# A change to a kernel

A Trainium2 kernel in raw Bass. Each change is traced through the code before it is run; then its result is given, and at the end why.

## The inputs

From the reference program:

~~~python
kernel_name = 'mk_flamingo_gated_d1_seqx_r4_7771a1'
~~~

The reference program's inputs, by name, type and shape:

~~~text
x: float32 [4, 1024, 256]
ctx_1024: float32 [4, 154, 256]
g_xattn: float32 [1]
g_ffn: float32 [1]
L0_xattn_Wq: float32 [256, 256]
L0_xattn_bq: float32 [256]
L0_xattn_Wk: float32 [256, 256]
L0_xattn_bk: float32 [256]
L0_xattn_Wv: float32 [256, 256]
L0_xattn_bv: float32 [256]
L0_xattn_Wo: float32 [256, 256]
L0_xattn_bo: float32 [256]
L0_ffn_w_fc: float32 [1024, 256]
L0_ffn_b_fc: float32 [1024]
L0_ffn_w_proj: float32 [256, 1024]
L0_ffn_b_proj: float32 [256]
~~~

## The kernel

This version passes the check below. Parts that the changes do not touch are left out, as marked.

~~~python
from contextlib import ExitStack
import concourse.bass as bass
from concourse import mybir
ALU = mybir.AluOpType
ACT = mybir.ActivationFunctionType
AX = mybir.AxisListType
F32 = mybir.dt.float32
BF16 = mybir.dt.bfloat16
I16 = mybir.dt.int16
I32 = mybir.dt.int32
P = 128
EXPONENT = 0x7F800000
TINY = 2.0 ** -123
STEP = 2.0 ** -3
INVERSE = 254 << 7
PAIR = 2
MASKED = -1.0e11
EPS = 1e-5
def build(nc, x, ctx_in, g_xattn, g_ffn, Wq, bq, Wk, bk, Wv, bv, Wo, bo, w_fc, b_fc, w_proj, b_proj, out):
    B, S, D = x.shape
    CTX = ctx_in.shape[1]
    HID = w_fc.shape[0]
    BLK = 32
    HEADS, DH = 16, 16
    KC = D // P
    XB, HB = D // BLK, HID // BLK
    HC = HID // P
    T = S // P
    GT = 4
    NG = T // GT
    HALF = HID // 2
    HG = HEADS // 4
    VG = 4 * DH
    RB = -(-CTX // 32)
    ROWS = RB * 32
    R1 = CTX - P
    FIRST = S - CTX
    U = P - R1
    assert KC == 2 and NG == 2 and HC == 8 and HG == 4 and FIRST == (T - 2) * P + U
    UNITS = [(rb, list(range(HG))) for rb in range(RB - 1)] + [(RB - 1, [0, 1]), (RB - 1, [2, 3])]
    NU = len(UNITS)
    KEYS = [min(32 * (rb + 1), CTX) for rb, _ in UNITS]
    SCORES = [(rb, par) for rb in range(RB) for par in range(2)]
    NS = len(SCORES)
    BKEYS = [min(32 * (rb + 1), CTX) for rb in range(RB)]
    def prob_at(rb, hg):
        return HG * sum(BKEYS[:rb]) + hg * BKEYS[rb]
    with ExitStack() as stack:
        def sb(name, shape, dt=F32):
            return stack.enter_context(nc.sbuf_tensor(name, shape, dt))
        def ps(name, shape, dt=F32):
            return stack.enter_context(nc.psum_tensor(name, shape, dt))
        def sem(name):
            return stack.enter_context(nc.semaphore(name))
        ident_b = sb("ident_b", [P, P], BF16)
# ... lines 56 to 81 left out
        wfcT = sb("wfcT", [P, KC, HID], BF16)
# ... lines 83 to 115 left out
        xn = sb("xn", [P, GT, D])
        x_amax = sb("x_amax", [P, GT, XB])
        x_exp = sb("x_exp", [P, GT, XB])
        x_step, x_inv = sb("x_step", [P, GT, XB], BF16), sb("x_inv", [P, GT, XB], BF16)
        xq = sb("xq", [P, GT, D], BF16)
        xqi = sb("xqi", [P, GT, D], I16)
        xqT = sb("xqT", [P, GT, KC, P], BF16)
        h = sb("h", [P, 4, HID])
        h_amax = sb("h_amax", [P, 4, HB])
        h_exp = sb("h_exp", [P, 4, HB])
        h_step, h_inv = sb("h_step", [P, 4, HB], BF16), sb("h_inv", [P, 4, HB], BF16)
        hq = sb("hq", [P, 4, HID], BF16)
        hqi = sb("hqi", [P, 4, HID], I16)
        hqT = sb("hqT", [P, 2, HC, P], BF16)
        fc_ps = [ps(f"fc_ps{i}", [P, HALF]) for i in range(2)]
        hT_ps = ps("hT_ps", [P, HC, P], BF16)
        y_ps = ps("y_ps", [P, 512])
        xT_ps = ps("xT_ps", [P, HC, P], BF16)
# ... lines 134 to 148 left out
        w_amax_done, w_exp_done, w_step_done, w_rounded, wq_done, wT_tr, wT_sb = (
            sem(n) for n in ("w_amax_done", "w_exp_done", "w_step_done", "w_rounded", "wq_done", "wT_tr", "wT_sb"))
# ... lines 151 to 155 left out
        score_mm, max_done, probs_done, pT_tr, pT_sb, pv_mm, rden_done, mrden_done, outs_done, oT_mm, oT_sb = (
            sem(n) for n in ("score_mm", "max_done", "probs_done", "pT_tr", "pT_sb", "pv_mm", "rden_done",
                             "mrden_done", "outs_done", "oT_mm", "oT_sb"))
        resa_mm, resa_done = sem("resa_mm"), sem("resa_done")
        x1_done, bn_done, mv_done, rstd_step, rstd_done, xn_done = (
            sem(n) for n in ("x1_done", "bn_done", "mv_done", "rstd_step", "rstd_done", "xn_done"))
        x_amax_done, x_exp_done, x_step_done, x_rounded, xq_done, xT_tr, xT_sb = (
            sem(n) for n in ("x_amax_done", "x_exp_done", "x_step_done", "x_rounded", "xq_done", "xT_tr", "xT_sb"))
        fc_mm, gelu_done, h_amax_done, h_exp_done, h_step_done, h_rounded, hq_done, hT_tr, hT_sb, y_mm = (
            sem(n) for n in ("fc_mm", "gelu_done", "h_amax_done", "h_exp_done", "h_step_done", "h_rounded",
                             "hq_done", "hT_tr", "hT_sb", "y_mm"))
        y_free = sem("y_free")
        x_groups = x.rearrange("b (g n p) d -> (b g) p n d", p=P, g=NG)
        out_groups = out.rearrange("b (g n p) d -> (b g) p n d", p=P, g=NG)
        def group_of(view, b, g):
            return view[bass.ds(NG * b + g, 1), :, :, :].rearrange("o p n d -> (o p) n d")
        def batch_rows(view, b, first, n):
            return view[bass.ds(b, 1), first:first + n, :].rearrange("o s d -> (o s) d")
        block = stack.enter_context(nc.Block())
        @block.sync
        def _(sp):
            def load_attention(b):
                sp.wait_ge(rowsn_done, b)
                sp.wait_ge(ctxT_tr, b)
                sp.dma_start(rows0[:, :], batch_rows(x, b, FIRST, P)).then_inc(rows_in, 16)
                sp.dma_start(rows1[:, :], batch_rows(x, b, FIRST + P, R1)).then_inc(rows_in, 16)
                sp.dma_start(ctx0[:, :], batch_rows(ctx_in, b, 0, P)).then_inc(ctx_rows_in, 16)
                sp.dma_start(ctx1[:, :], batch_rows(ctx_in, b, P, R1)).then_inc(ctx_rows_in, 16)
            def load_x(b, g, later):
                if later:
                    sp.wait_ge(x1_done, NG * (b - 1) + g + 1)
                sp.dma_start(xin[:, g, :, :], group_of(x_groups, b, g)).then_inc(x_in[g], 16)
            def store(b, g):
                sp.wait_ge(y_free, 1 + T * b + GT * (g + 1))
                sp.dma_start(group_of(out_groups, b, g), result[:, g, :, :]).then_inc(stored[g], 16)
            sp.dma_start(rows0[:, :], batch_rows(x, 0, FIRST, P)).then_inc(rows_in, 16)
            sp.dma_start(rows1[:, :], batch_rows(x, 0, FIRST + P, R1)).then_inc(rows_in, 16)
            sp.dma_start(wk_sb[:, :, :], Wk.rearrange("(c p) n -> p c n", p=P)).then_inc(wk_in, 16)
            sp.dma_start(wq_sb[:, :, :], Wq.rearrange("(c p) n -> p c n", p=P)).then_inc(wq_in, 16)
            sp.dma_start(bv_rows[:, :], bv[None, :].broadcast_to([P, D])).then_inc(bv_in, 16)
            sp.dma_start(wv_sb[:, :, :], Wv.rearrange("(c p) n -> p c n", p=P)).then_inc(wv_in, 16)
            sp.dma_start(bo_rows[:, :], bo[None, :].broadcast_to([P, D])).then_inc(bo_in, 16)
            sp.dma_start(wproj_raw[:, :, :], w_proj.rearrange("(c p) k -> p c k", p=P)).then_inc(wproj_in, 16)
            sp.wait_ge(bias_zeroed, 1)
            sp.dma_start(bias_row[0:65:32, 0:HID], b_fc[None, :].broadcast_to([3, HID])).then_inc(bias_in, 16)
            sp.dma_start(bias_row[0:65:32, HID:HID + D], b_proj[None, :].broadcast_to([3, D])).then_inc(bias_in, 16)
            sp.dma_start(wo_sb[:, :, :], Wo.rearrange("(c p) n -> p c n", p=P)).then_inc(wo_in, 16)
            load_x(0, 0, False)
            load_x(0, 1, False)
            load_attention(1)
            with sp.Fori(0, B - 2) as b:
                for g in range(NG):
                    load_x(b + 1, g, True)
                store(b, 0)
                load_attention(b + 2)
                store(b, 1)
            for g in range(NG):
                load_x(B - 1, g, True)
            for b in (B - 2, B - 1):
                for g in range(NG):
                    store(b, g)
            for g in range(NG):
                sp.wait_ge(stored[g], 16 * B + 16)
        @block.gpsimd
        def _(pool):
            nc.gpsimd.memset(a_mv[:, :, :], 0.0).then_inc(a_mv_zeroed, 1)
            for a in (ident_f, ident_b, first_causal):
# ... lines 223 to 289 left out
        def _(pe):
            mm, tr = nc.tensor.matmul, nc.tensor.transpose
            def turn_ctx(b):
                pe.wait_ge(ctx_rows_in, 32 * b + 32)
                if isinstance(b, int) and b == 0:
                    pe.wait_ge(const_done, 2)
                for c in range(KC):
                    tr(att_c[:, c * CTX:c * CTX + P], ctx0[:, c * P:(c + 1) * P], ident_f[:, :])
                    i = tr(att_c[:, c * CTX + P:(c + 1) * CTX], ctx1[:, c * P:(c + 1) * P], ident_f[0:R1, 0:R1])
                i.then_inc(ctxT_tr, 1)
            def turn_rows(b):
                pe.wait_ge(rowsn_done, b + 1)
                for c in range(KC):
                    tr(att_b[:, c * ROWS:c * ROWS + P], rowsn0[:, c * P:(c + 1) * P], ident_f[:, :])
                    i = tr(att_b[:, c * ROWS + P:c * ROWS + CTX], rowsn1[:, c * P:(c + 1) * P], ident_f[0:R1, 0:R1])
                i.then_inc(rowsT_tr, 1)
            def project_k(b):
                pe.wait_ge(ctxT_sb, b + 1)
                if isinstance(b, int) and b == 0:
                    pe.wait_ge(wk_in, 16)
                else:
                    pe.wait_ge(resa_done, b)
                for c in range(KC):
                    for k in range(KC):
                        i = mm(att_a[:, c * CTX:(c + 1) * CTX], wk_sb[:, k, c * P:(c + 1) * P], ctxT[:, k, :],
                               start=(k == 0), stop=(k == KC - 1))
                i.then_inc(k_mm, 1)
            def project_q(b):
                if isinstance(b, int) and b == 0:
                    pe.wait_ge(wq_in, 16)
                pe.wait_ge(rowsT_sb, b + 1)
                for c in range(KC):
                    for k in range(KC):
                        i = mm(att_b[:, c * ROWS:(c + 1) * ROWS], wq_sb[:, k, c * P:(c + 1) * P], rowsT[:, k, :],
                               start=(k == 0), stop=(k == KC - 1))
                i.then_inc(q_mm, 1)
            def project_v(b):
                if isinstance(b, int) and b == 0:
                    pe.wait_ge(wv_in, 16)
                pe.wait_ge(kT_sb, b + 1)
                for k in range(KC):
                    mm(att_a[:, 0:D], ctxT[:, k, 0:P], wv_sb[:, k, :], start=(k == 0), stop=(k == KC - 1))
                for k in range(KC):
                    i = mm(att_a[0:R1, D:2 * D], ctxT[:, k, P:CTX], wv_sb[:, k, :], start=(k == 0),
                           stop=(k == KC - 1))
                i.then_inc(v_mm, 1)
            def mean_values(b):
                pe.wait_ge(qT_sb, b + 1)
                pe.wait_ge(v_sb, b + 1)
                for hg in range(HG):
                    mean = att_b[64 * (hg % 2):64 * (hg % 2) + 64, hg // 2:hg // 2 + 1]
                    mm(mean, v0[:, hg, 0:VG], inv_ctx[:, :], start=True, stop=False)
                    i = mm(mean, v1[:, hg, 0:VG], inv_ctx[0:R1, :], start=False, stop=True)
                i.then_inc(mean_mm, 1)
            def project_mean(b):
                if isinstance(b, int) and b == 0:
                    pe.wait_ge(wo_in, 16)
                pe.wait_ge(mean_sb, b + 1)
                for c in range(KC):
                    i = mm(att_a[:, 0:D], attT[:, c, 0:P], wo_sb[:, c, :], start=(c == 0), stop=(c == KC - 1))
                i.then_inc(resm_mm, 1)
            def scores(b, s):
                rb, par = SCORES[s]
                n, keys, bank = NS * b + s, BKEYS[rb], score_ps[s % 3]
                if s == 0:
                    if isinstance(b, int) and b == 0:
                        pe.wait_ge(masks_done, 1)
                    pe.wait_ge(resm_done, b + 1)
                if s == 1:
                    pe.wait_ge(mean_sb, b + 1)
                if s >= 3:
                    pe.wait_ge(probs_done, n - 2)
                part = slice(64 * par, 64 * par + 64)
                w = keys - 32 * rb
                for i in range(2):
                    mm(bank[:, i * keys:(i + 1) * keys], qdiag[part, i, rb, :, :], kT[part, i, 0:keys],
                       start=True, stop=False)
                    last = mm(bank[:, i * keys + 32 * rb:(i + 1) * keys], ident_b[:, :], causal[:, 0:w],
                              start=False, stop=True)
                last.then_inc(score_mm, 1)
            def turn_probs(b, u):
                rb, gs = UNITS[u]
                n, keys = NU * b + u, KEYS[u]
                if u == 0:
                    pe.wait_ge(probs_done, NS * b + NS)
                else:
                    pe.wait_ge(pT_sb, n)
                for i, hg in enumerate(gs):
                    at = prob_at(rb, hg)
                    turn = mm if i == 0 and keys == 64 else tr
                    last = turn(att_a[0:min(keys, P), i * P:(i + 1) * P], probs[:, at:at + min(keys, P)],
                                ident_f[:, :])
                    if keys > P:
                        last = tr(att_a[0:keys - P, (2 + i) * P:(3 + i) * P], probs[:, at + P:at + keys],
                                  ident_f[:, :])
                last.then_inc(pT_tr, 1)
            def weigh_values(b, u):
                rb, gs = UNITS[u]
                n, keys = NU * b + u, KEYS[u]
                pe.wait_ge(pT_sb, n + 1)
                for i, hg in enumerate(gs):
                    k = min(keys, P)
                    last = mm(att_b[:, i * (VG + 1):(i + 1) * (VG + 1)], probsT[0:k, i, :], v0[0:k, hg, :],
                              start=True, stop=(keys <= P))
                    if keys > P:
                        last = mm(att_b[:, i * (VG + 1):(i + 1) * (VG + 1)], probsT[0:keys - P, 2 + i, :],
                                  v1[:, hg, :], start=False, stop=True)
                last.then_inc(pv_mm, 1)
            def turn_outs(b, u):
                rb, gs = UNITS[u]
                pe.wait_ge(outs_done, NU * b + u + 1)
                if u >= 1:
                    pe.wait_ge(oT_sb, NU * b + u)
                for i, hg in enumerate(gs):
                    part = slice(64 * (hg % 2), 64 * (hg % 2) + 64)
                    last = mm(att_c[part, 32 * (hg // 2):32 * (hg // 2) + 32], outs[:, i, :, :], fold[:, :],
                              start=True, stop=True)
                last.then_inc(oT_mm, 1)
            def project_attention(b):
                pe.wait_ge(oT_sb, NU * b + NU)
                for t in range(2):
                    first = R1 + P * t
                    for c in range(KC):
                        last = mm(att_a[:, t * D:(t + 1) * D], attT[:, c, first:first + P], wo_sb[:, c, :],
                                  start=(c == 0), stop=(c == KC - 1))
                last.then_inc(resa_mm, 1)
            def turn_x(b, g):
                if isinstance(b, int) and b == 0 and g == 0:
                    pe.wait_ge(wT_sb, 2)
                pe.wait_ge(xq_done, NG * b + g + 1)
                for t in range(GT):
                    for c in range(KC):
                        last = tr(xT_ps[:, KC * t + c, :], xq[:, t, c * P:(c + 1) * P], ident_b[:, :])
                last.then_inc(xT_tr, 1)
            def fc(b, t, first):
                n = T * b + t
                if first and t == 0:
                    pe.wait_ge(wT_sb, 4)
                    pe.wait_ge(bias3_done, 3)
                if t % GT == 0:
                    pe.wait_ge(xT_sb, NG * b + t // GT + 1)
                for s in range(2):
                    if not (first and t == 0):
                        pe.wait_ge(gelu_done, 2 * n - 1 + s)
                    cols = slice(s * HALF, (s + 1) * HALF)
                    mm(fc_ps[s][:, :], ones_b[:, :], bias3[:, cols], start=True, stop=False)
                    for c in range(KC):
                        last = mm(fc_ps[s][:, :], xqT[:, t % GT, c, :], wfcT[:, c, cols], start=False,
                                  stop=(c == KC - 1))
                    last.then_inc(fc_mm, 1)
            def turn_h(b, t):
                pe.wait_ge(hq_done, T * b + t + 1)
                for c in range(HC):
                    last = tr(hT_ps[:, c, :], hq[:, t % 4, c * P:(c + 1) * P], ident_b[:, :])
                last.then_inc(hT_tr, 1)
            def proj(b, t):
                n = T * b + t
                pe.wait_ge(y_free, n + 1)
                mm(y_ps[:, 0:D], ones_b[:, :], bias3[:, HID:HID + D], start=True, stop=False)
                pe.wait_ge(hT_sb, n + 1)
                for c in range(HC):
                    last = mm(y_ps[:, 0:D], hqT[:, t % 2, c, :], wprojT[:, c, :], start=False, stop=(c == HC - 1))
                last.then_inc(y_mm, 1)
            def body(b):
                fc(b, 2, False); project_attention(b); fc(b, 3, False); turn_h(b, 0); turn_ctx(b + 1)
                proj(b, 0); turn_rows(b + 1); project_k(b + 1); turn_h(b, 1); project_q(b + 1)
                project_v(b + 1); proj(b, 1); turn_x(b, 1); mean_values(b + 1); fc(b, 4, False)
                project_mean(b + 1); turn_h(b, 2); fc(b, 5, False); proj(b, 2); turn_h(b, 3)
                scores(b + 1, 0); fc(b, 6, False); scores(b + 1, 1); scores(b + 1, 2); proj(b, 3)
                scores(b + 1, 3); scores(b + 1, 4); scores(b + 1, 5); turn_h(b, 4); scores(b + 1, 6)
                scores(b + 1, 7); scores(b + 1, 8); scores(b + 1, 9); fc(b, 7, False); turn_probs(b + 1, 0)
                weigh_values(b + 1, 0); proj(b, 4); turn_probs(b + 1, 1); turn_outs(b + 1, 0)
                weigh_values(b + 1, 1); turn_probs(b + 1, 2); turn_h(b, 5); turn_outs(b + 1, 1)
                weigh_values(b + 1, 2); proj(b, 5); turn_h(b, 6); turn_probs(b + 1, 3); turn_x(b + 1, 0)
                turn_outs(b + 1, 2); weigh_values(b + 1, 3); turn_probs(b + 1, 4); fc(b + 1, 0, False)
                turn_outs(b + 1, 3); weigh_values(b + 1, 4); proj(b, 6); turn_probs(b + 1, 5)
                fc(b + 1, 1, False); turn_h(b, 7); turn_outs(b + 1, 4); weigh_values(b + 1, 5); proj(b, 7)
                turn_outs(b + 1, 5)
            def last_body(b):
                project_attention(b); turn_h(b, 0); fc(b, 2, False); proj(b, 0); turn_h(b, 1)
                fc(b, 3, False); turn_x(b, 1); proj(b, 1); fc(b, 4, False); fc(b, 5, False); turn_h(b, 2)
                fc(b, 6, False); proj(b, 2); turn_h(b, 3); fc(b, 7, False); proj(b, 3); turn_h(b, 4)
                proj(b, 4); turn_h(b, 5); proj(b, 5); turn_h(b, 6); proj(b, 6); turn_h(b, 7); proj(b, 7)
            def turn_weight(k):
                pe.wait_ge(wq_done, k // 2 + 1)
                for c in range(HC):
                    last = tr(w_ps[k][:, c, :], (hq[:, c // 4, (c % 4) * D + k * P:(c % 4) * D + (k + 1) * P] if k < 2
                                                 else hq[:, k, c * P:(c + 1) * P]), ident_b[:, :])
                last.then_inc(wT_tr, 1)
            turn_ctx(0); project_k(0); turn_rows(0); project_q(0); project_v(0); mean_values(0)
            project_mean(0); scores(0, 0); scores(0, 1); scores(0, 2); scores(0, 3); turn_weight(0)
            scores(0, 4); scores(0, 5); scores(0, 6); turn_weight(1); scores(0, 7); scores(0, 8)
            scores(0, 9); turn_probs(0, 0); weigh_values(0, 0); turn_probs(0, 1); turn_weight(2)
            turn_outs(0, 0); weigh_values(0, 1); turn_x(0, 0); turn_probs(0, 2); turn_outs(0, 1)
            turn_weight(3); weigh_values(0, 2); turn_probs(0, 3); fc(0, 0, True); turn_outs(0, 2)
            weigh_values(0, 3); turn_probs(0, 4); turn_outs(0, 3); weigh_values(0, 4); turn_probs(0, 5)
            fc(0, 1, True); turn_outs(0, 4); weigh_values(0, 5); turn_outs(0, 5)
            with pe.Fori(0, B - 1) as b:
                body(b)
            last_body(B - 1)
        @block.scalar
        def _(act):
            run = nc.scalar.activation
            def norm_rows(b):
                act.wait_ge(rows_in, 32 * b + 32)
                act.wait_ge(a_rstd_done, b + 1)
                run(rowsn0[:, :], rows0[:, :], ACT.Identity, bias=a_shift[:, 0:1], scale=a_rstd[:, 0:1])
                run(rowsn1[:, :], rows1[:, :], ACT.Identity, bias=a_shift[0:R1, 1:2], scale=a_rstd[0:R1, 1:2])\
                    .then_inc(rowsn_done, 1)
            def copy_ctxT(b):
                act.wait_ge(ctxT_tr, b + 1)
                run(ctxT[:, :, :], att_c[:, 0:KC * CTX], ACT.Copy).then_inc(ctxT_sb, 1)
            def copy_kT(b):
                if isinstance(b, int) and b == 0:
                    act.wait_ge(bkq_in, 32)
                act.wait_ge(k_mm, b + 1)
                for c in range(KC):
                    last = run(kT[:, c, :], att_a[:, c * CTX:(c + 1) * CTX], ACT.Identity, bias=bk_sb[:, c:c + 1])
                last.then_inc(kT_sb, 1)
            def copy_rowsT(b):
                if isinstance(b, int) and b == 0:
                    act.wait_ge(zeroed, 12)
                act.wait_ge(rowsT_tr, b + 1)
                run(rowsT[:, :, 0:CTX], att_b[:, 0:KC * ROWS].rearrange("p (c r) -> p c r", c=KC)[:, :, 0:CTX],
                    ACT.Copy).then_inc(rowsT_sb, 1)
            def spread_q(b):
                if isinstance(b, int) and b == 0:
                    act.wait_ge(masks_done, 2)
                act.wait_ge(q_mm, b + 1)
                for c in range(KC):
                    for j in range(4):
                        last = run(qdiag[:, c, :, j, :], att_b[:, c * ROWS:(c + 1) * ROWS].rearrange(
                            "p (n r) -> p n r", r=32), ACT.Identity, bias=bq_spread[:, c, j:j + 1],
                            scale=query_mask[:, j:j + 1])
                last.then_inc(qT_sb, 1)
            def spread_mean(b):
                act.wait_ge(mean_mm, b + 1)
                run(attT[:, :, 0:P], att_b[:, 0:KC, None].broadcast_to([P, KC, P]), ACT.Copy).then_inc(mean_sb, 1)
            def exp_scores(b, s):
                rb, par = SCORES[s]
                keys = BKEYS[rb]
                act.wait_ge(max_done, NS * b + s + 1)
                for i in range(2):
                    at = prob_at(rb, 2 * i + par)
                    last = run(probs[:, at:at + keys], score_ps[s % 3][:, i * keys:(i + 1) * keys], ACT.Exp,
                               bias=neg_max[:, rb, par, i:i + 1])
                last.then_inc(probs_done, 1)
            def copy_probsT(b, u):
                gs, keys = UNITS[u][1], KEYS[u]
                act.wait_ge(pT_tr, NU * b + u + 1)
                w, k = len(gs) * P, min(keys, P)
                last = run(probsT[0:k, 0:len(gs), :], att_a[0:k, 0:w], ACT.Copy)
                if keys > P:
                    last = run(probsT[0:keys - P, 2:4, :], att_a[0:keys - P, 2 * P:4 * P], ACT.Copy)
                last.then_inc(pT_sb, 1)
            def norm_x(b, g):
                act.wait_ge(rstd_done, NG * b + g + 1)
                for t in range(GT):
                    last = run(xn[:, t, :].rearrange("p (n w k) -> p n k w", w=BLK, k=PAIR),
                               xt[:, g, t, :].rearrange("p (n k w) -> p n k w", w=BLK, k=PAIR), ACT.Identity,
                               bias=shift[:, t:t + 1], scale=rstd[:, t:t + 1])
                last.then_inc(xn_done, 1)
            def copy_xT(b, g):
                act.wait_ge(xT_tr, NG * b + g + 1)
                run(xqT[:, :, :, :], xT_ps[:, :, :], ACT.Copy).then_inc(xT_sb, 1)
            def gelu(b, t):
                n = T * b + t
                for s in range(2):
                    act.wait_ge(fc_mm, 2 * n + s + 1)
                    run(h[:, t % 4, s * HALF:(s + 1) * HALF], fc_ps[s][:, :], ACT.Gelu).then_inc(gelu_done, 1)
            def copy_hT(b, t):
                act.wait_ge(hT_tr, T * b + t + 1)
                run(hqT[:, t % 2, :, :], hT_ps[:, :, :], ACT.Copy).then_inc(hT_sb, 1)
            def body(b):
                gelu(b, 2); copy_hT(b, 0); copy_ctxT(b + 1); gelu(b, 3); norm_rows(b + 1); norm_x(b, 1)
                copy_rowsT(b + 1); copy_hT(b, 1); copy_kT(b + 1); spread_q(b + 1); copy_xT(b, 1)
                spread_mean(b + 1); gelu(b, 4); copy_hT(b, 2); gelu(b, 5); copy_hT(b, 3); gelu(b, 6)
                exp_scores(b + 1, 0); exp_scores(b + 1, 1); exp_scores(b + 1, 2); exp_scores(b + 1, 3)
                exp_scores(b + 1, 4); exp_scores(b + 1, 5); exp_scores(b + 1, 6); exp_scores(b + 1, 7)
                copy_hT(b, 4); exp_scores(b + 1, 8); exp_scores(b + 1, 9); copy_probsT(b + 1, 0)
                norm_x(b + 1, 0); copy_probsT(b + 1, 1); copy_probsT(b + 1, 2); copy_hT(b, 5); gelu(b, 7)
                copy_probsT(b + 1, 3); copy_xT(b + 1, 0); copy_hT(b, 6); copy_probsT(b + 1, 4)
                gelu(b + 1, 0); copy_probsT(b + 1, 5); copy_hT(b, 7); gelu(b + 1, 1)
            def last_body(b):
                gelu(b, 2); copy_hT(b, 0); norm_x(b, 1); gelu(b, 3); copy_hT(b, 1); copy_xT(b, 1)
                gelu(b, 4); gelu(b, 5); copy_hT(b, 2); gelu(b, 6); copy_hT(b, 3); gelu(b, 7); copy_hT(b, 4)
                copy_hT(b, 5); copy_hT(b, 6); copy_hT(b, 7)
            act.dma_start(ctx0[:, :], batch_rows(ctx_in, 0, 0, P)).then_inc(ctx_rows_in, 16)
            act.dma_start(ctx1[:, :], batch_rows(ctx_in, 0, P, R1)).then_inc(ctx_rows_in, 16)
            as_cols = "(c p) -> p c"
            for a, source in ((bk_sb, bk), (bq_sb, bq)):
                act.dma_start(a[:, :], source.rearrange(as_cols, p=P), allow_slow_non_contiguous=True)\
                    .then_inc(bkq_in, 16)
            act.dma_start(wfc_raw[:, :, :], w_fc.rearrange("(c p) d -> p c d", p=P)).then_inc(wfc_in, 16)
            def first_bias_part():
                act.wait_ge(bias_in, 32)
                run(bias3[:, 0:HID].rearrange("a (n w k) -> a n k w", w=BLK, k=PAIR),
                    bias_row[:, 0:HID].rearrange("a (n k w) -> a n k w", w=BLK, k=PAIR), ACT.Copy)
                run(bias3[:, HID:HID + D], bias_row[:, HID:HID + D], ACT.Copy).then_inc(bias3_done, 1)
            def second_bias_part():
                act.wait_ge(bias_split, 1)
                run(bias3[32:33, :], bias_rest[32:33, :], ACT.Copy).then_inc(bias3_done, 1)
            def tanh_gates():
                act.wait_ge(gates_in, 32)
                run(tanh_g[:, :], gates[:, :], ACT.Tanh).then_inc(tanh_done, 1)
            def copy_weight(k):
                act.wait_ge(wT_tr, k + 1)
                if k < 2:
                    run(wfcT[:, k, :].rearrange("p (n w k) -> p n k w", w=BLK, k=PAIR),
                        w_ps[k].rearrange("p c (n k w) -> p (c n) k w", w=BLK, k=PAIR), ACT.Copy).then_inc(wT_sb, 1)
                else:
                    run(wprojT[:, :, (k - 2) * P:(k - 1) * P], w_ps[k], ACT.Copy).then_inc(wT_sb, 1)
            copy_ctxT(0); norm_rows(0); copy_kT(0); copy_rowsT(0); spread_q(0); tanh_gates(); spread_mean(0)
            exp_scores(0, 0); first_bias_part(); exp_scores(0, 1); exp_scores(0, 2); copy_weight(0)
            exp_scores(0, 3); norm_x(0, 0); exp_scores(0, 4); exp_scores(0, 5); exp_scores(0, 6)
            exp_scores(0, 7); exp_scores(0, 8); exp_scores(0, 9); second_bias_part(); copy_probsT(0, 0)
            copy_probsT(0, 1); copy_weight(1); copy_weight(2); copy_probsT(0, 2); copy_xT(0, 0)
            copy_weight(3); copy_probsT(0, 3); gelu(0, 0); copy_probsT(0, 4); copy_probsT(0, 5); gelu(0, 1)
            with act.Fori(0, B - 1) as b:
                body(b)
            last_body(B - 1)
        @block.vector
        def _(dve):
            tt, ts, red = nc.vector.tensor_tensor, nc.vector.tensor_scalar, nc.vector.tensor_reduce
            def paired(a):
                return a.rearrange("p t (n w k) -> p (t n) w k", w=BLK, k=PAIR)
            def over_block(magic):
                pairs = magic.rearrange("p t (n o k) -> p (t n) o k", o=1, k=PAIR)
                return pairs.broadcast_to([P, pairs.shape[1], BLK, PAIR])
# ... lines 619 to 633 left out
            def mean_residual(b, later):
# ... lines 635 to 637 left out
                if later:
                    dve.wait_ge(x1_done, NG * b)
                nc.vector.scalar_tensor_tensor(out=res_mean[:, :], in0=att_a[:, 0:D], scalar=tanh_g[:, 0:1],
                                               in1=gated_bo[:, :], op0=ALU.mult, op1=ALU.add).then_inc(resm_done, 1)
            def max_scores(b, s):
                rb, par = SCORES[s]
                keys = BKEYS[rb]
                dve.wait_ge(score_mm, NS * b + s + 1)
                red(neg_max[:, rb, par, :], score_ps[s % 3][:, 0:2 * keys].rearrange("p (g k) -> p g k", k=keys),
                    AX.X, ALU.max, negate=True).then_inc(max_done, 1)
            def weigh_outs(b, u):
                gs = len(UNITS[u][1])
# ... lines 650 to 667 left out
            def att_residual(b):
                dve.wait_ge(x1_done, NG * b + 2)
                dve.wait_ge(resa_mm, b + 1)
                nc.vector.scalar_tensor_tensor(out=xt[:, 1, 2:4, :], in0=att_a[:, :].rearrange("p (t d) -> p t d", t=2),
# ... lines 672 to 684 left out
            def quant_x_max(b, g):
                n = NG * b + g
                dve.wait_ge(xn_done, n + 1)
                red(x_amax[:, :, :].rearrange("p t (n k) -> p (t n) k", k=PAIR),
                    xn[:, :, :].rearrange("p t (n w k) -> p (t n) k w", w=BLK, k=PAIR), AX.X, ALU.max,
                    apply_absolute_value=True).then_inc(x_amax_done, 1)
            def quant_x_exp(b, g):
                n = NG * b + g
                dve.wait_ge(x_amax_done, n + 1)
                ts(x_exp[:, :, :].bitcast(I32), x_amax[:, :, :].bitcast(I32), EXPONENT, None, ALU.bitwise_and)\
                    .then_inc(x_exp_done, 1)
            def quant_x_step(b, g):
                n = NG * b + g
                dve.wait_ge(x_exp_done, n + 1)
                ts(x_step[:, :, :], x_exp[:, :, :], TINY, STEP, ALU.max, ALU.mult).then_inc(x_step_done, 1)
                dve.wait_ge(x_step_done, 2 * n + 1)
                ts(x_inv[:, :, :].bitcast(I16), x_step[:, :, :].bitcast(I16), -1, INVERSE, ALU.mult, ALU.add)\
                    .then_inc(x_step_done, 1)
            def quant_x_round(b, g):
                n = NG * b + g
                dve.wait_ge(x_step_done, 2 * n + 2)
                tt(paired(xqi[:, :, :]), paired(xn[:, :, :]), over_block(x_inv[:, :, :]), ALU.mult).then_inc(x_rounded, 1)
            def quant_x_scale(b, g):
                n = NG * b + g
                dve.wait_ge(x_rounded, n + 1)
                tt(paired(xq[:, :, :]), paired(xqi[:, :, :]), over_block(x_step[:, :, :]), ALU.mult)\
                    .then_inc(xq_done, 1)
            def quant_h_max(b, t):
                n = T * b + t
                dve.wait_ge(gelu_done, 2 * n + 2)
                red(h_amax[:, t % 4, :].rearrange("p (n k) -> p n k", k=PAIR),
                    h[:, t % 4, :].rearrange("p (n w k) -> p n k w", w=BLK, k=PAIR), AX.X, ALU.max,
                    apply_absolute_value=True).then_inc(h_amax_done, 1)
            def quant_h_exp(b, t):
                n = T * b + t
                dve.wait_ge(h_amax_done, n + 1)
                ts(h_exp[:, t % 4, :].bitcast(I32), h_amax[:, t % 4, :].bitcast(I32), EXPONENT, None, ALU.bitwise_and)\
                    .then_inc(h_exp_done, 1)
            def quant_h_step(b, t):
                n = T * b + t
                dve.wait_ge(h_exp_done, n + 1)
                ts(h_step[:, t % 4, :], h_exp[:, t % 4, :], TINY, STEP, ALU.max, ALU.mult)\
                    .then_inc(h_step_done, 1)
                dve.wait_ge(h_step_done, 2 * n + 1)
                ts(h_inv[:, t % 4, :].bitcast(I16), h_step[:, t % 4, :].bitcast(I16), -1, INVERSE, ALU.mult, ALU.add)\
                    .then_inc(h_step_done, 1)
            def quant_h_round(b, t):
                n = T * b + t
                dve.wait_ge(h_step_done, 2 * n + 2)
                tt(paired(hqi[:, t % 4:t % 4 + 1, :]), paired(h[:, t % 4:t % 4 + 1, :]),
                   over_block(h_inv[:, t % 4:t % 4 + 1, :]), ALU.mult).then_inc(h_rounded, 1)
            def quant_h_scale(b, t):
                n = T * b + t
                dve.wait_ge(h_rounded, n + 1)
                tt(paired(hq[:, t % 4:t % 4 + 1, :]), paired(hqi[:, t % 4:t % 4 + 1, :]),
                   over_block(h_step[:, t % 4:t % 4 + 1, :]), ALU.mult).then_inc(hq_done, 1)
            def add_y(b, t):
                g = t // GT
                if t % GT == 0:
                    dve.wait_ge(stored[g], 16 * b + 16)
                dve.wait_ge(y_mm, T * b + t + 1)
                nc.vector.scalar_tensor_tensor(out=result[:, g, t % GT, :], in0=y_ps[:, 0:D], scalar=tanh_g[:, 1:2],
                                               in1=xt[:, g, t % GT, :], op0=ALU.mult, op1=ALU.add)\
                    .then_inc(y_free, 1)
# ... lines 749 to 770 left out
            def last_body(b):
                quant_h_max(b, 1); quant_h_exp(b, 1); att_residual(b); quant_h_step(b, 1); stats_x(b, 1)
                quant_h_round(b, 1); quant_h_max(b, 2); quant_h_scale(b, 1); add_y(b, 0); quant_x_max(b, 1)
                quant_h_exp(b, 2); quant_x_exp(b, 1); quant_x_step(b, 1); quant_x_round(b, 1)
                quant_h_step(b, 2); quant_x_scale(b, 1); quant_h_max(b, 3); quant_h_round(b, 2)
                quant_h_exp(b, 3); add_y(b, 1); quant_h_step(b, 3); quant_h_scale(b, 2)
                quant_h_round(b, 3); quant_h_max(b, 4); quant_h_scale(b, 3); quant_h_exp(b, 4)
                quant_h_max(b, 5); quant_h_step(b, 4); quant_h_exp(b, 5); quant_h_round(b, 4)
                quant_h_max(b, 6); quant_h_scale(b, 4); add_y(b, 2); quant_h_step(b, 5)
                quant_h_exp(b, 6); quant_h_max(b, 7); quant_h_round(b, 5); add_y(b, 3); quant_h_step(b, 6)
                quant_h_exp(b, 7); quant_h_scale(b, 5); quant_h_round(b, 6); quant_h_step(b, 7)
                add_y(b, 4); quant_h_scale(b, 6); quant_h_round(b, 7); add_y(b, 5); quant_h_scale(b, 7)
                add_y(b, 6); add_y(b, 7)
            def quant_w_max(i):
                dve.wait_ge(*((wfc_in, 16), (wproj_in, 16))[i])
                red(w_amax[:, i, :], w_raw[i].rearrange("p c (k w) -> p (c k) w", w=BLK), AX.X, ALU.max,
                    apply_absolute_value=True).then_inc(w_amax_done, 1)
            def quant_w_exp(i):
                dve.wait_ge(w_amax_done, i + 1)
                ts(w_exp[:, i, :].bitcast(I32), w_amax[:, i, :].bitcast(I32), EXPONENT, None, ALU.bitwise_and)\
                    .then_inc(w_exp_done, 1)
# ... lines 792 to 797 left out
            def quant_w_round(i):
                dve.wait_ge(w_step_done, 2 * i + 2)
                tt(wqi[:, i, :].rearrange("p (n w k) -> p n k w", w=BLK, k=PAIR),
                   w_raw[i].rearrange("p c (n k w) -> p (c n) k w", w=BLK, k=PAIR),
                   w_inv[:, i, :].rearrange("p (n k o) -> p n k o", k=PAIR, o=1)
                   .broadcast_to([P, HC * XB // PAIR, PAIR, BLK]), ALU.mult).then_inc(w_rounded, 1)
            def quant_w_scale(i):
                dve.wait_ge(w_rounded, i + 1)
                tt(paired(hq[:, 2 * i:2 * i + 2, :]), paired(wqi[:, i:i + 1, :]),
                   over_block(w_step[:, i:i + 1, :]), ALU.mult).then_inc(wq_done, 1)
            w_raw = (wfc_raw[:, :, :], wproj_raw[:, :, :])
            nc.vector.memset(bias_row[:, :], 0.0).then_inc(bias_zeroed, 1)
            dve.sem_inc(y_free, 1)
            for g in range(NG):
                dve.sem_inc(stored[g], 16)
            nc.vector.memset(head_mask[:, :], 0.0).then_inc(mask_step, 1)
            dve.wait_ge(a_mv_zeroed, 1)
            def make_masks():
                dve.wait_ge(mask_step, 1)
                dve.wait_ge(const_done, 5)
# ... lines 818 to 825 left out
            def spread_bq():
                dve.wait_ge(bkq_in, 32)
                dve.wait_ge(masks_done, 1)
                tt(bq_spread[:, :, :], bq_sb[:, :, None].broadcast_to([P, KC, 4]),
                   query_mask[:, None, :].broadcast_to([P, KC, 4]), ALU.mult).then_inc(masks_done, 1)
# ... lines 831 to 837 left out
            def second_bias_part():
                dve.wait_ge(bias_split, 1)
                nc.vector.tensor_copy(bias3[64:65, :], bias_rest[64:65, :]).then_inc(bias_split, 1)
            def second_bias_rest():
                dve.wait_ge(bias_split, 2)
                tt(bias_rest[64:65, :], bias_rest[64:65, :], bias3[64:65, :], ALU.subtract).then_inc(bias_split, 1)
            def third_bias_part():
                dve.wait_ge(bias_split, 3)
                nc.vector.tensor_copy(bias3[64:65, :], bias_rest[64:65, :]).then_inc(bias3_done, 1)
            def gate_bo():
                dve.wait_ge(tanh_done, 1)
                dve.wait_ge(bo_in, 16)
                ts(gated_bo[:, :], bo_rows[:, :], tanh_g[:, 0:1], None, ALU.mult).then_inc(gbo_done, 1)
# ... lines 851 to 864 left out
_INS = ["x", "ctx_1024", "g_xattn", "g_ffn", "L0_xattn_Wq", "L0_xattn_bq", "L0_xattn_Wk", "L0_xattn_bk",
        "L0_xattn_Wv", "L0_xattn_bv", "L0_xattn_Wo", "L0_xattn_bo", "L0_ffn_w_fc", "L0_ffn_b_fc",
        "L0_ffn_w_proj", "L0_ffn_b_proj"]
def kernel(**inputs):
# ... lines 869 to 873 left out
    for name in _INS:
        a = np.ascontiguousarray(inputs[name])
        arrays[f"in_{name}"] = a
        args.append(nc.dram_tensor(f"in_{name}", a.shape, mybir.dt.from_np(a.dtype), kind="ExternalInput").ap())
    x = inputs["x"]
    args.append(nc.dram_tensor("out_0", x.shape, mybir.dt.from_np(x.dtype), kind="ExternalOutput").ap())
# ... lines 880 to 882 left out
~~~

## The check

Each version is built for the chip and then run in the instruction-level simulator with its race detector on. The run must end, and the outputs must be finite and agree with the reference within bounds. A version can fail by a data race, a semaphore race, a deadlock, NaN or inf, wrong values, a read of memory that it has not written, or a refusal by the build. The simulator fills memory that was never written with NaN and refuses most reads of bytes that still belong to an earlier tile. The race detector takes semaphore waits and drains, with what follows from them, as order. Queue order serves between TensorE's matmuls and transposes, except in the row-tile case below; on another engine it does not order a compute instruction's write after an earlier compute instruction's read, whatever the distance. It also counts as data races, when nothing orders them, two engines on one PSUM bank and 32-partition quadrant, reads included; two matmuls from different row tiles of one tiling mode into one bank and quadrant; and two Pool instructions in which different Q7 cores both read or both write the same 16 partitions, the cores being counted from each operand's start partition. A wait on an engine's compute instruction covers its earlier compute instructions. Most reads of SBUF or PSUM bytes last written under another tensor's name are refused, padding included.

## Change 1, to the kernel above

~~~diff
--- before.py
+++ after.py
@@ -119,7 +119,7 @@
         x_step, x_inv = sb("x_step", [P, GT, XB], BF16), sb("x_inv", [P, GT, XB], BF16)
         xq = sb("xq", [P, GT, D], BF16)
         xqi = sb("xqi", [P, GT, D], I16)
-        xqT = sb("xqT", [P, GT, KC, P], BF16)
+        xqT = sb("xqT", [P, NG, GT * KC, P], BF16)
         h = sb("h", [P, 4, HID])
         h_amax = sb("h_amax", [P, 4, HB])
         h_exp = sb("h_exp", [P, 4, HB])
@@ -159,11 +159,13 @@
         resa_mm, resa_done = sem("resa_mm"), sem("resa_done")
         x1_done, bn_done, mv_done, rstd_step, rstd_done, xn_done = (
             sem(n) for n in ("x1_done", "bn_done", "mv_done", "rstd_step", "rstd_done", "xn_done"))
-        x_amax_done, x_exp_done, x_step_done, x_rounded, xq_done, xT_tr, xT_sb = (
-            sem(n) for n in ("x_amax_done", "x_exp_done", "x_step_done", "x_rounded", "xq_done", "xT_tr", "xT_sb"))
-        fc_mm, gelu_done, h_amax_done, h_exp_done, h_step_done, h_rounded, hq_done, hT_tr, hT_sb, y_mm = (
+        x_amax_done, x_exp_done, x_step_done, x_rounded, xq_done = (
+            sem(n) for n in ("x_amax_done", "x_exp_done", "x_step_done", "x_rounded", "xq_done"))
+        xT_sb = [sem(f"xT_sb{g}") for g in range(NG)]
+        hT_sb = [sem(f"hT_sb{i}") for i in range(2)]
+        fc_mm, gelu_done, h_amax_done, h_exp_done, h_step_done, h_rounded, hq_done, y_mm = (
             sem(n) for n in ("fc_mm", "gelu_done", "h_amax_done", "h_exp_done", "h_step_done", "h_rounded",
-                             "hq_done", "hT_tr", "hT_sb", "y_mm"))
+                             "hq_done", "y_mm"))
         y_free = sem("y_free")
         x_groups = x.rearrange("b (g n p) d -> (b g) p n d", p=P, g=NG)
         out_groups = out.rearrange("b (g n p) d -> (b g) p n d", p=P, g=NG)
@@ -185,6 +187,17 @@
                 if later:
                     sp.wait_ge(x1_done, NG * (b - 1) + g + 1)
                 sp.dma_start(xin[:, g, :, :], group_of(x_groups, b, g)).then_inc(x_in[g], 16)
+            def turn_x(b, g):
+                sp.wait_ge(xq_done, NG * b + g + 1)
+                if b >= 1:
+                    sp.wait_ge(fc_mm, 2 * (T * (b - 1) + GT * (g + 1)))
+                sp.dma_start_transpose(xqT[:, g, :, :], xq[:, :, :].rearrange("p t d -> p (t d)")).then_inc(xT_sb[g], 16)
+            def turn_h(b, t):
+                n = T * b + t
+                sp.wait_ge(hq_done, n + 1)
+                if n >= 2:
+                    sp.wait_ge(y_mm, n - 1)
+                sp.dma_start_transpose(hqT[:, t % 2, :, :], hq[:, t % 4, :]).then_inc(hT_sb[t % 2], 16)
             def store(b, g):
                 sp.wait_ge(y_free, 1 + T * b + GT * (g + 1))
                 sp.dma_start(group_of(out_groups, b, g), result[:, g, :, :]).then_inc(stored[g], 16)
@@ -203,17 +216,30 @@
             load_x(0, 0, False)
             load_x(0, 1, False)
             load_attention(1)
-            with sp.Fori(0, B - 2) as b:
-                for g in range(NG):
-                    load_x(b + 1, g, True)
+            turn_x(0, 0)
+            turn_h(0, 0)
+            for b in range(B):
+                more = b + 1 < B
+                if more:
+                    load_x(b + 1, 0, True)
+                turn_h(b, 1)
+                turn_x(b, 1)
+                if more:
+                    load_x(b + 1, 1, True)
+                turn_h(b, 2)
+                turn_h(b, 3)
+                if b + 2 < B:
+                    load_attention(b + 2)
+                turn_h(b, 4)
                 store(b, 0)
-                load_attention(b + 2)
+                turn_h(b, 5)
+                turn_h(b, 6)
+                if more:
+                    turn_x(b + 1, 0)
+                turn_h(b, 7)
+                if more:
+                    turn_h(b + 1, 0)
                 store(b, 1)
-            for g in range(NG):
-                load_x(B - 1, g, True)
-            for b in (B - 2, B - 1):
-                for g in range(NG):
-                    store(b, g)
             for g in range(NG):
                 sp.wait_ge(stored[g], 16 * B + 16)
         @block.gpsimd
@@ -413,63 +439,50 @@
                         last = mm(att_a[:, t * D:(t + 1) * D], attT[:, c, first:first + P], wo_sb[:, c, :],
                                   start=(c == 0), stop=(c == KC - 1))
                 last.then_inc(resa_mm, 1)
-            def turn_x(b, g):
-                if isinstance(b, int) and b == 0 and g == 0:
-                    pe.wait_ge(wT_sb, 2)
-                pe.wait_ge(xq_done, NG * b + g + 1)
-                for t in range(GT):
-                    for c in range(KC):
-                        last = tr(xT_ps[:, KC * t + c, :], xq[:, t, c * P:(c + 1) * P], ident_b[:, :])
-                last.then_inc(xT_tr, 1)
             def fc(b, t, first):
                 n = T * b + t
                 if first and t == 0:
                     pe.wait_ge(wT_sb, 4)
                     pe.wait_ge(bias3_done, 3)
                 if t % GT == 0:
-                    pe.wait_ge(xT_sb, NG * b + t // GT + 1)
+                    pe.wait_ge(xT_sb[t // GT % NG], 16 * (b + t // T + 1))
                 for s in range(2):
                     if not (first and t == 0):
                         pe.wait_ge(gelu_done, 2 * n - 1 + s)
                     cols = slice(s * HALF, (s + 1) * HALF)
                     mm(fc_ps[s][:, :], ones_b[:, :], bias3[:, cols], start=True, stop=False)
                     for c in range(KC):
-                        last = mm(fc_ps[s][:, :], xqT[:, t % GT, c, :], wfcT[:, c, cols], start=False,
+                        last = mm(fc_ps[s][:, :], xqT[:, t // GT % NG, KC * (t % GT) + c, :], wfcT[:, c, cols], start=False,
                                   stop=(c == KC - 1))
                     last.then_inc(fc_mm, 1)
-            def turn_h(b, t):
-                pe.wait_ge(hq_done, T * b + t + 1)
-                for c in range(HC):
-                    last = tr(hT_ps[:, c, :], hq[:, t % 4, c * P:(c + 1) * P], ident_b[:, :])
-                last.then_inc(hT_tr, 1)
             def proj(b, t):
                 n = T * b + t
                 pe.wait_ge(y_free, n + 1)
                 mm(y_ps[:, 0:D], ones_b[:, :], bias3[:, HID:HID + D], start=True, stop=False)
-                pe.wait_ge(hT_sb, n + 1)
+                pe.wait_ge(hT_sb[t % 2], 16 * (T // 2 * b + t // 2 + 1))
                 for c in range(HC):
                     last = mm(y_ps[:, 0:D], hqT[:, t % 2, c, :], wprojT[:, c, :], start=False, stop=(c == HC - 1))
                 last.then_inc(y_mm, 1)
             def body(b):
-                fc(b, 2, False); project_attention(b); fc(b, 3, False); turn_h(b, 0); turn_ctx(b + 1)
-                proj(b, 0); turn_rows(b + 1); project_k(b + 1); turn_h(b, 1); project_q(b + 1)
-                project_v(b + 1); proj(b, 1); turn_x(b, 1); mean_values(b + 1); fc(b, 4, False)
-                project_mean(b + 1); turn_h(b, 2); fc(b, 5, False); proj(b, 2); turn_h(b, 3)
+                fc(b, 2, False); project_attention(b); fc(b, 3, False); turn_ctx(b + 1)
+                proj(b, 0); turn_rows(b + 1); project_k(b + 1); project_q(b + 1)
+                project_v(b + 1); proj(b, 1); mean_values(b + 1); fc(b, 4, False)
+                project_mean(b + 1); fc(b, 5, False); proj(b, 2)
                 scores(b + 1, 0); fc(b, 6, False); scores(b + 1, 1); scores(b + 1, 2); proj(b, 3)
-                scores(b + 1, 3); scores(b + 1, 4); scores(b + 1, 5); turn_h(b, 4); scores(b + 1, 6)
+                scores(b + 1, 3); scores(b + 1, 4); scores(b + 1, 5); scores(b + 1, 6)
                 scores(b + 1, 7); scores(b + 1, 8); scores(b + 1, 9); fc(b, 7, False); turn_probs(b + 1, 0)
                 weigh_values(b + 1, 0); proj(b, 4); turn_probs(b + 1, 1); turn_outs(b + 1, 0)
-                weigh_values(b + 1, 1); turn_probs(b + 1, 2); turn_h(b, 5); turn_outs(b + 1, 1)
-                weigh_values(b + 1, 2); proj(b, 5); turn_h(b, 6); turn_probs(b + 1, 3); turn_x(b + 1, 0)
+                weigh_values(b + 1, 1); turn_probs(b + 1, 2); turn_outs(b + 1, 1)
+                weigh_values(b + 1, 2); proj(b, 5); turn_probs(b + 1, 3)
                 turn_outs(b + 1, 2); weigh_values(b + 1, 3); turn_probs(b + 1, 4); fc(b + 1, 0, False)
                 turn_outs(b + 1, 3); weigh_values(b + 1, 4); proj(b, 6); turn_probs(b + 1, 5)
-                fc(b + 1, 1, False); turn_h(b, 7); turn_outs(b + 1, 4); weigh_values(b + 1, 5); proj(b, 7)
+                fc(b + 1, 1, False); turn_outs(b + 1, 4); weigh_values(b + 1, 5); proj(b, 7)
                 turn_outs(b + 1, 5)
             def last_body(b):
-                project_attention(b); turn_h(b, 0); fc(b, 2, False); proj(b, 0); turn_h(b, 1)
-                fc(b, 3, False); turn_x(b, 1); proj(b, 1); fc(b, 4, False); fc(b, 5, False); turn_h(b, 2)
-                fc(b, 6, False); proj(b, 2); turn_h(b, 3); fc(b, 7, False); proj(b, 3); turn_h(b, 4)
-                proj(b, 4); turn_h(b, 5); proj(b, 5); turn_h(b, 6); proj(b, 6); turn_h(b, 7); proj(b, 7)
+                project_attention(b); fc(b, 2, False); proj(b, 0)
+                fc(b, 3, False); proj(b, 1); fc(b, 4, False); fc(b, 5, False)
+                fc(b, 6, False); proj(b, 2); fc(b, 7, False); proj(b, 3)
+                proj(b, 4); proj(b, 5); proj(b, 6); proj(b, 7)
             def turn_weight(k):
                 pe.wait_ge(wq_done, k // 2 + 1)
                 for c in range(HC):
@@ -480,7 +493,7 @@
             project_mean(0); scores(0, 0); scores(0, 1); scores(0, 2); scores(0, 3); turn_weight(0)
             scores(0, 4); scores(0, 5); scores(0, 6); turn_weight(1); scores(0, 7); scores(0, 8)
             scores(0, 9); turn_probs(0, 0); weigh_values(0, 0); turn_probs(0, 1); turn_weight(2)
-            turn_outs(0, 0); weigh_values(0, 1); turn_x(0, 0); turn_probs(0, 2); turn_outs(0, 1)
+            turn_outs(0, 0); weigh_values(0, 1); turn_probs(0, 2); turn_outs(0, 1)
             turn_weight(3); weigh_values(0, 2); turn_probs(0, 3); fc(0, 0, True); turn_outs(0, 2)
             weigh_values(0, 3); turn_probs(0, 4); turn_outs(0, 3); weigh_values(0, 4); turn_probs(0, 5)
             fc(0, 1, True); turn_outs(0, 4); weigh_values(0, 5); turn_outs(0, 5)
@@ -549,31 +562,24 @@
                                xt[:, g, t, :].rearrange("p (n k w) -> p n k w", w=BLK, k=PAIR), ACT.Identity,
                                bias=shift[:, t:t + 1], scale=rstd[:, t:t + 1])
                 last.then_inc(xn_done, 1)
-            def copy_xT(b, g):
-                act.wait_ge(xT_tr, NG * b + g + 1)
-                run(xqT[:, :, :, :], xT_ps[:, :, :], ACT.Copy).then_inc(xT_sb, 1)
             def gelu(b, t):
                 n = T * b + t
                 for s in range(2):
                     act.wait_ge(fc_mm, 2 * n + s + 1)
                     run(h[:, t % 4, s * HALF:(s + 1) * HALF], fc_ps[s][:, :], ACT.Gelu).then_inc(gelu_done, 1)
-            def copy_hT(b, t):
-                act.wait_ge(hT_tr, T * b + t + 1)
-                run(hqT[:, t % 2, :, :], hT_ps[:, :, :], ACT.Copy).then_inc(hT_sb, 1)
             def body(b):
-                gelu(b, 2); copy_hT(b, 0); copy_ctxT(b + 1); gelu(b, 3); norm_rows(b + 1); norm_x(b, 1)
-                copy_rowsT(b + 1); copy_hT(b, 1); copy_kT(b + 1); spread_q(b + 1); copy_xT(b, 1)
-                spread_mean(b + 1); gelu(b, 4); copy_hT(b, 2); gelu(b, 5); copy_hT(b, 3); gelu(b, 6)
+                gelu(b, 2); copy_ctxT(b + 1); gelu(b, 3); norm_rows(b + 1); norm_x(b, 1)
+                copy_rowsT(b + 1); copy_kT(b + 1); spread_q(b + 1)
+                spread_mean(b + 1); gelu(b, 4); gelu(b, 5); gelu(b, 6)
                 exp_scores(b + 1, 0); exp_scores(b + 1, 1); exp_scores(b + 1, 2); exp_scores(b + 1, 3)
                 exp_scores(b + 1, 4); exp_scores(b + 1, 5); exp_scores(b + 1, 6); exp_scores(b + 1, 7)
-                copy_hT(b, 4); exp_scores(b + 1, 8); exp_scores(b + 1, 9); copy_probsT(b + 1, 0)
-                norm_x(b + 1, 0); copy_probsT(b + 1, 1); copy_probsT(b + 1, 2); copy_hT(b, 5); gelu(b, 7)
-                copy_probsT(b + 1, 3); copy_xT(b + 1, 0); copy_hT(b, 6); copy_probsT(b + 1, 4)
-                gelu(b + 1, 0); copy_probsT(b + 1, 5); copy_hT(b, 7); gelu(b + 1, 1)
+                exp_scores(b + 1, 8); exp_scores(b + 1, 9); copy_probsT(b + 1, 0)
+                norm_x(b + 1, 0); copy_probsT(b + 1, 1); copy_probsT(b + 1, 2); gelu(b, 7)
+                copy_probsT(b + 1, 3); copy_probsT(b + 1, 4)
+                gelu(b + 1, 0); copy_probsT(b + 1, 5); gelu(b + 1, 1)
             def last_body(b):
-                gelu(b, 2); copy_hT(b, 0); norm_x(b, 1); gelu(b, 3); copy_hT(b, 1); copy_xT(b, 1)
-                gelu(b, 4); gelu(b, 5); copy_hT(b, 2); gelu(b, 6); copy_hT(b, 3); gelu(b, 7); copy_hT(b, 4)
-                copy_hT(b, 5); copy_hT(b, 6); copy_hT(b, 7)
+                gelu(b, 2); norm_x(b, 1); gelu(b, 3)
+                gelu(b, 4); gelu(b, 5); gelu(b, 6); gelu(b, 7)
             act.dma_start(ctx0[:, :], batch_rows(ctx_in, 0, 0, P)).then_inc(ctx_rows_in, 16)
             act.dma_start(ctx1[:, :], batch_rows(ctx_in, 0, P, R1)).then_inc(ctx_rows_in, 16)
             as_cols = "(c p) -> p c"
@@ -603,7 +609,7 @@
             exp_scores(0, 0); first_bias_part(); exp_scores(0, 1); exp_scores(0, 2); copy_weight(0)
             exp_scores(0, 3); norm_x(0, 0); exp_scores(0, 4); exp_scores(0, 5); exp_scores(0, 6)
             exp_scores(0, 7); exp_scores(0, 8); exp_scores(0, 9); second_bias_part(); copy_probsT(0, 0)
-            copy_probsT(0, 1); copy_weight(1); copy_weight(2); copy_probsT(0, 2); copy_xT(0, 0)
+            copy_probsT(0, 1); copy_weight(1); copy_weight(2); copy_probsT(0, 2)
             copy_weight(3); copy_probsT(0, 3); gelu(0, 0); copy_probsT(0, 4); copy_probsT(0, 5); gelu(0, 1)
             with act.Fori(0, B - 1) as b:
                 body(b)
~~~

### Trace

1. The hunks, in order:
   - `xqT` becomes `[P, NG, GT * KC, P]`, one 8x128 slice per group. It grows by 2 KiB per partition.
   - Semaphores `xT_tr` and `hT_tr` go. `xT_sb` and `hT_sb` become lists of two, counted in 16s.
   - SP gains `turn_x` and `turn_h`, DMA transposes from `xq` and `hq` into `xqT` and `hqT`.
   - The SP loop becomes a Python loop that mixes loads, transposes and stores.
   - PE loses `turn_x` and `turn_h`. `fc` and `proj` wait on the new semaphores and `fc` has a new `xqT` index. `body`, `last_body` and the prologue drop the turns.
   - ACT loses `copy_xT` and `copy_hT` everywhere.

2. Shapes and indices. `hq[:, t % 4, :]` is [128, 1024] bf16 and its destination is [128, 8, 128]. Block c holds columns 128c to 128c+127 turned, as the old `tr(hT_ps[:, c, :], ...)` did. For x, the flattened column is t*256 + c*128, so the block is 2t + c. `fc` reads `KC * (t % GT) + c`, the same number. With t = 5, the group is 5//4%2 = 1 and the blocks are 2 and 3. The values agree.

3. Are the transposes legal? The Trainium skill's DMA page asks for HWDGE, an SBUF destination, a 2-byte dtype and a partition count that is a multiple of 16. SP, bf16 and 128 satisfy these. It also warns of silent corruption from two transposing streams, but every transpose here is issued from SP, which is one stream.

4. Semaphore counts. `turn_h` for t = 0, 2, 4, 6 increments `hT_sb[0]` by 16 each. `proj(b, t)` waits for 16*(4b + t//2 + 1): (0,0) gives 16, (0,6) gives 64, (1,0) gives 80. Can two transposes on one semaphore be in flight together? `turn_h` n waits `y_mm >= n - 1`, so proj(n-2) is done, and that proj waited for the full count of the earlier transpose. For x, `turn_x(1,0)` waits fc_mm >= 2*(0+4) = 8, meaning fc(0,3) is done, and fc(0,0) had waited for 16. No semaphore race appears here.

5. Overwriting the destinations. `hqT[:, t % 2]` was last read by proj(n-2), covered by `y_mm >= n - 1`. `xqT[:, g]` was last read by fc(b-1, 4g+3), whose s=1 increment brings fc_mm to exactly 2*(8(b-1)+4(g+1)). Both are covered.

6. Overwriting `xq` while the DMA reads it. `quant_x_scale(b,1)` depends on `norm_x(b,1)`, which ACT issues after `gelu(b,2)`. That waits for fc(b,2), which follows fc(b,0) and its wait on `xT_sb[0]`. `norm_x(b+1,0)` follows `gelu(b,6)`, hence fc(b,4) and `xT_sb[1]`. Ordered.

7. Overwriting `hq` slot t%4 by `quant_h_scale(n+4)`. In PE `body`, proj(b,0) precedes fc(b,4), proj(b,1) precedes fc(b,5), proj(b,2) precedes fc(b,6), proj(b,3) precedes fc(b,7), proj(b,4) and proj(b,5) precede fc(b+1,0) and fc(b+1,1), and proj(b,6) and proj(b,7) precede the next fc(.,2) and fc(.,3). In `last_body` the order is `fc(b, 4); fc(b, 5); fc(b, 6); proj(b, 2); fc(b, 7); proj(b, 3)`, so fc(b,6) comes before proj(b,2). DVE still issues `quant_h_scale(b,6)` after `add_y(b,2)`, which waits for y_mm of proj(b,2), hence for the transpose. `quant_h_scale(b,7)` follows `add_y(b,5)`. The `hq` buffer is safe.

8. The removed PE `turn_h` also carried `pe.wait_ge(hq_done, T * b + t + 1)`. What else did that wait order? It told PE, and through fc_mm told ACT, that DVE had finished reading `h[:, t % 4]`. `gelu` writes h[:, t%4] behind `act.wait_ge(fc_mm, 2 * n + s + 1)` alone. In `body`, proj(n) before fc(n+4) restores this: hT_sb implies SP's hq_done wait, which implies the round is done.

9. The same in `last_body`, with gelu(b,6) writing h[:, 2].
   - The reader is `quant_h_round(b,2)`, through `paired(h[:, t % 4:t % 4 + 1, :])`, on DVE.
   - Before the change PE ran `turn_h(b, 2)` ahead of fc(b,6), and ACT ran `copy_hT(b, 2)` ahead of gelu(b,6). Both are gone.
   - What does PE know now when fc(b,6) completes? proj(b,1) gives `hT_sb[1]`, so hq_done for t=1, and y_free 8b+2, so `add_y(b,0)`. fc(b,4) gives `xT_sb[1]`, so SP's `xq_done` 2b+2, so `quant_x_scale(b,1)`. fc(b,6) itself waits for gelu_done of t=5, which is ACT's own progress.
   - DVE order is `quant_x_scale(b, 1); quant_h_max(b, 3); quant_h_round(b, 2)`. The latest DVE point known is `quant_x_scale(b,1)`, two instructions before the round. `quant_h_max(b,2)` is earlier and is covered; the round is not.
   - ACT's own `last_body` waits are `rstd_done` in `norm_x(b,1)` and fc_mm. rstd_done precedes the xn chain, so it is earlier still.
   No chain leads from the read of h[:, 2] to its overwrite.

10. Could SP add the order? Before fc(b,6) PE depends on SP at the latest through the `turn_h(b,1)` and `turn_x(b,1)` completions. `turn_h(b,2)`, with its hq_done wait, comes later in SP order and is waited for only in proj(b,2), after fc(b,6). Nothing there closes it.

11. Slot 3, gelu(b,7) against `quant_h_round(b,3)`. fc(b,7) now follows proj(b,2), which gives hq_done for t=2 and y_free for `add_y(b,1)`. DVE runs `quant_h_scale(b, 2)` and then `quant_h_round(b, 3)`, so this read is also uncovered. Slot 1: gelu(b,5) follows proj(b,1), so hq_done for t=1 covers its round. Slot 0 is covered by proj(b,0).

12. Deadlock. In the SP loop, `turn_h(b,1)` needs DVE work that precedes x group 1. `load_attention(b+2)` needs rowsn_done b+2 and ctxT_tr b+2, both produced early in body b. `store(b,0)` needs `add_y(b,3)`, after turn_h(b,3). `store(b,1)` comes last in the loop body; `add_y(b+1,4)` and SP's final `stored` wait need it. In `last_body` DVE reaches `quant_x_scale(b,1)` with only proj(b,0) needed. DVE's `body` is left out, so its interleaving cannot be walked; no cycle shows in the printed lines.

13. PSUM. Removing the turns only removes uses of `hT_ps` and `xT_ps`. fc(0,0) still waits `wT_sb` 4. The definition of `w_ps` is left out, but no new access to it exists.

14. Weighing. Indices, counts and DMA buffers hold. The certain fault is in the last batch: ACT's gelu(b,6) and gelu(b,7) overwrite `h` slots 2 and 3 with no wait chain after DVE's round reads. A detector that works from waits should report this on any schedule. Forecast: a data race on `h`.

Verdict before the run: it fails with a data race (chance of passing: 6 in 100).

### Result

The version failed with a data race.

~~~text
RaceCondition: Single-core race (core 0)
WRITE(h) without proper synchronization with prior op READ(h) which is DVE instruction #502, but this WRITE is only synchronized with DVE instructions through #500.
Prior Instruction I-2211 : DVE TensorTensor wait:S[h_step_done]>=54 out=[dt.int16@hqi_set+2048:[[4096, 128], [1, 1024]]] in=[dt.float32@h_set+2048:[[4096, 128], [1, 1024]], dt.bfloat16@h_inv_set+64:[[128, 128], [2, 16], [0, 32], [1, 2]]] op=AluOpType.mult  update:S[h_rounded]++1
Current Instruction I-1585 : ACT Activation wait:S[fc_mm]>=61 out=[dt.float32@h_set+2048:[[4096, 128], [1, 512]]] in=[dt.float32@fc_ps0_set:[[512, 128], [1, 512]], 0, 1, 0] func=ActivationFunctionType.Gelu  update:S[gelu_done]++1
~~~

## Trying a fix

Step 9 found it: `fc_mm`>=61 is gelu(3,6), writing `h` slot 2; `h_step_done`>=54 is quant_h_round(3,2), DVE #502, while ACT is synchronized only through #500. Step 11's slot 3 has the same gap. Each proj must precede the fc four tiles later, as in `body`.

~~~diff
--- before.py
+++ after.py
@@ -482,5 +482,5 @@
                 project_attention(b); fc(b, 2, False); proj(b, 0)
                 fc(b, 3, False); proj(b, 1); fc(b, 4, False); fc(b, 5, False)
-                fc(b, 6, False); proj(b, 2); fc(b, 7, False); proj(b, 3)
+                proj(b, 2); fc(b, 6, False); proj(b, 3); fc(b, 7, False)
                 proj(b, 4); proj(b, 5); proj(b, 6); proj(b, 7)
             def turn_weight(k):
~~~

Each `hT_sb` wait carries SP's `hq_done` wait, hence the round of slot 2 or 3, into `fc_mm` and so to `gelu`. The new risk is deadlock. proj(b,2) needs `add_y(b, 1)`, before any use of tile 6; proj(b,3) needs `add_y(b, 2)`, which follows `quant_h_max(b, 6)` but precedes `quant_h_max(b, 7)`. Both waits can be met and no count changes. A fault hidden behind the first, in left-out lines, remains possible. Chance of passing: 88 in 100.

The patched version passed the check.

The pass confirms the cure: with the two proj calls moved ahead, no race on `h` remains in slot 2 or 3, and the run ends; it was not run on a chip. The patch gives up the freedom of `fc(b, 6)` and `fc(b, 7)` to start before `proj(b, 2)` and `proj(b, 3)`. "Each proj must precede" is too strong: a wait of ACT on `h_rounded` in `gelu` could order the same pairs.

## Why change 1 failed

In the passing kernel `turn_h(b, 2)` stood ahead of `fc(b, 6)`, and `copy_hT(b, 2)` ahead of `gelu(b, 6)`. Their `hq_done` chain covered the read.

The deciding rule, that data races are accesses nothing orders, is the check's. The Trainium skill's architecture overview calls unsynchronised concurrent access a real hazard, so a chip is exposed too; not run.

The trace in hindsight. The forecast was right, and step 9 decided it: its "two instructions before the round" matches #500 and #502. Step 11's second pair, `gelu(b, 7)` against `quant_h_round(b, 3)`, is not named by the message; the patched version orders it too, through `proj(b, 3)` ahead of `fc(b, 7)`. Step 12 rested partly on the left-out DVE `body`; the patched version ended its run with the diff's SP order untouched, which settles that doubt for the simulator. Step 13 left `w_ps` open, since its definition is not printed; the pass reports no conflict there.

To carry over. When instructions that wait are removed or moved to another engine, as the PE transposes and ACT copies were here, list what their waits also ordered, here DVE's reads of `h` before the next `gelu` into that slot, and recheck it separately in every unrolled order, the last body included.
